# A change to a kernel

A Trainium2 kernel in raw Bass. Each change is traced through the code before it is run; then its result is given, and at the end why.

## The inputs

The reference program's inputs, by name, type and shape:

~~~text
x: float32 [64, 32, 256]
ctx_1024: float32 [64, 257, 256]
mask_Bx1xSxS2_bf0: bool [64, 1, 32, 257]
L0_xattn_q_w: float32 [256, 256]
L0_xattn_q_b: float32 [256]
L0_xattn_k_w: float32 [256, 256]
L0_xattn_k_b: float32 [256]
L0_xattn_v_w: float32 [256, 256]
L0_xattn_v_b: float32 [256]
L0_xattn_o_w: float32 [256, 256]
L0_xattn_o_b: float32 [256]
L0_attn_Wq: float32 [256, 256]
L0_attn_bq: float32 [256]
L0_attn_Wk: float32 [256, 256]
L0_attn_bk: float32 [256]
L0_attn_Wv: float32 [256, 256]
L0_attn_bv: float32 [256]
L0_attn_Wo: float32 [256, 256]
L0_attn_bo: float32 [256]
L0_ffn_weight: float8_e4m3fn [256, 256]
L0_ffn_weight_scale: float32 []
L0_ffn_bias: float32 [256]
L1_xattn_w_q: float32 [256, 256]
L1_xattn_b_q: float32 [256]
L1_xattn_w_k: float32 [256, 256]
L1_xattn_b_k: float32 [256]
L1_xattn_w_v: float32 [256, 256]
L1_xattn_b_v: float32 [256]
L1_xattn_w_o: float32 [256, 256]
L1_xattn_b_o: float32 [256]
L1_attn_gate_w1: float32 [256, 64]
L1_attn_gate_b1: float32 [64]
L1_attn_gate_w2: float32 [64, 32]
L1_attn_gate_b2: float32 [32]
L1_attn_U_w: float32 [256, 32]
L1_attn_V_w: float32 [256, 32]
L1_attn_conv_w: float32 [256, 3]
L1_attn_out_w: float32 [32, 256]
L1_attn_out_b: float32 [256]
L1_ffn_router_w: float32 [256, 8]
L1_ffn_router_b: float32 [8]
L1_ffn_sw1: float32 [256, 512]
L1_ffn_sb1: float32 [512]
L1_ffn_sw2: float32 [512, 256]
L1_ffn_sb2: float32 [256]
L1_ffn_rw1: float32 [8, 256, 512]
L1_ffn_rb1: float32 [8, 512]
L1_ffn_rw2: float32 [8, 512, 256]
L1_ffn_rb2: float32 [8, 256]
~~~

## The kernel

This version passes the check below. Parts that the changes do not touch are left out, as marked.

~~~python
from contextlib import ExitStack
import numpy as np
import concourse.bass as bass
from concourse import mybir
F32 = mybir.dt.float32
F32R = mybir.dt.float32r
BF16 = mybir.dt.bfloat16
I32 = mybir.dt.int32
U8 = mybir.dt.uint8
FP8 = mybir.dt.float8e4
ALU = mybir.AluOpType
ACT = mybir.ActivationFunctionType
AX = mybir.AxisListType
B, S, D = 64, 32, 256
SK = 257
SP = SK + SK % 2
P = 128
NT = B * S // P
# ... lines 19 to 24 stand in the diff
U = 4
R, GH = 32, 64
E, HID = 8, 512
# ... lines 28 to 35 left out
def build(nc, a):
    with ExitStack() as ctx:
        def sb(name, shape, dt=F32):
            return ctx.enter_context(nc.sbuf_tensor(name, shape, dt))
        def sem(name):
            return ctx.enter_context(nc.semaphore(name))
        x1_weights = ctx.enter_context(ExitStack())
        def x1_sb(name, shape, dt=F32):
            return x1_weights.enter_context(nc.sbuf_tensor(name, shape, dt, side="right"))
        class Scratch(ExitStack):
            def __call__(self, name, shape, dt=F32):
                return self.enter_context(nc.sbuf_tensor(name, shape, dt))
        psum = ctx.enter_context(nc.psum_tensor("psum", [P, 8, 512], F32))
        x = sb("x", [P, NT, D])
        ln_mv = sb("ln_mv", [P, NT, 2])
        ln_rstd = sb("ln_rstd", [P, NT])
# ... lines 52 to 58 stand in the diff
        consts_cast = sem("consts_cast")
        x_tiles = a["x"].rearrange("(t p) c -> p t c", p=P)
        out_tiles = a["out"].rearrange("(t p) c -> p t c", p=P)
        x_stats = sem("x_stats")
        chain = sem("chain")
        chained = [0]
        passed = {}
        def hold(eng, semaphore, count):
            if eng not in passed:
                passed[eng] = sem(f"passed_{len(passed)}")
            eng.wait_ge(semaphore, count)
            eng.sem_inc(passed[eng], 1)
        def link(dve, ins, n=1):
# ... lines 72 to 89 left out
        def dve_rstd(dve, n):
            dve.wait_ge(sqrt_ready, layers.index(n) + 1)
            r, s = ln_rstd[:, :], ln_tmp[:, 1, :]
            link(dve, nc.vector.reciprocal(r, ln_tmp[:, 0, :]))
            link(dve, nc.vector.scalar_tensor_tensor(out=s, in0=ln_mv[:, :, 1], scalar=eps[:, 0:1], in1=r,
                                                     op0=ALU.add, op1=ALU.mult))
            link(dve, nc.vector.tensor_tensor(s, s, r, ALU.mult))
            link(dve, nc.vector.tensor_scalar(s, s, -0.5, 1.5, ALU.mult, ALU.add))
            ins = nc.vector.tensor_tensor(r, r, s, ALU.mult)
            ins.then_inc(rstd_ready, 1)
            dve.wait_ge(rstd_ready, layers.index(n) + 1)
        def dve_normalise(t, out):
            return nc.vector.tensor_scalar(out, x[:, t, :], ln_mv[:, t, 0:1], ln_rstd[:, bass.ds(t, 1)],
                                           ALU.subtract, ALU.mult)
        class Small:
            def __init__(self, name, cross):
                self.name, self.cross = name, cross
        sm_xn = sb("sm_xn", [P, U, D])
# ... lines 108 to 352 stand in the diff
        def pool_bias(pool, norm_ready, x_biased, bias_ready, b_o):
            pool.wait_ge(bias_ready, 1)
# ... lines 355 to 375 stand in the diff
        f8_w = sb("f8_w", [P, KC, D], BF16)
        f8 = {s: sem(f"ffn0_{s}") for s in (
# ... lines 378 to 441 left out
                    nc.gpsimd.tensor_tensor(x[:, t, :], x[:, t, :], f8_bias[:], ALU.add).then_inc(f8["x_biased"], 1)
# ... lines 443 to 460 left out
        def ffn_scalar(act):
            act_sqrt(act, "ffn0")
            act.wait_ge(f8["shift_ready"], 1)
            def normalise(i):
                for u in range(U):
                    t = U * i + u
                    nc.scalar.activation(f8_xn[:, i % 2, u, :], x[:, t, :], ACT.Identity, bias=f8_shift[:, t:t + 1],
                                         scale=ln_rstd[:, t:t + 1]).then_inc(f8["norm_ready"], 1)
# ... lines 469 to 506 left out
            nc.vector.tensor_tensor(x1_bo[:], bank(0, 0)[:, 0:D], x1_bo[:], ALU.add).then_inc(x1["bias_ready"], 1)
# ... lines 508 to 630 left out
            def scores(t, par, b):
                for m in range(KC):
                    kv_taken(pe, place(f"k{m}", b), t - (b == 0))
                if b == 0:
                    pe.wait_ge(x1["q_spread"], t + 1)
                if not (isinstance(t, int) and t + b == 0):
                    pe.wait_ge(x1["max_ready"], J * t + G * b)
                for m in range(KC):
                    for half in range(2):
                        j = 2 * m + half
                        for rg in range(G):
                            rows = slice(32 * rg, 32 * rg + 32)
                            mm = nc.tensor.matmul(psum[S * j:S * (j + 1), 2 + rg, 0:SK], x1_qs[rows, par, half, m, b * S:(b + 1) * S],
                                                  x1_k[rows, b % 2, m, 0:SK], start=True, stop=True, skip_group_check=True)
                mm.then_inc(x1["scores_done"], 1)
# ... lines 646 to 763 left out
                        nc.vector.tensor_tensor(rinv, rinv, x1_void[:], ALU.add).then_inc(x1["rinv_ready"], 1)
# ... lines 765 to 784 left out
                        nc.vector.tensor_copy(x1_pT[:, c].rearrange("p r k s -> p (r k s)"), psum[:, 6, :]).then_inc(x1["pT_ready"], 1)
# ... lines 786 to 880 left out
                    nc.vector.tensor_tensor(x[:, U * i + u, :], bank(u, 0)[:, 0:D], x[:, U * i + u, :], ALU.add).then_inc(mx["x_updated"], 1)
# ... lines 882 to 884 left out
        def mix_tensor(pe):
# ... lines 886 to 894 left out
            for i in range(ROUNDS):
# ... lines 896 to 913 left out
                for u in range(U):
                    nc.tensor.matmul(bank(u, 0)[:, 0:D], mx_glob[on_u, u * P:(u + 1) * P], mx_wo[on_u, :], start=False, stop=True,
                                     skip_group_check=True).then_inc(mx["out_done"], 1)
        def mix_scalar(act):
# ... lines 918 to 920 left out
            def take(i):
                for u in range(U):
                    act.wait_ge(mx["xT_done"], U * i + (u // 2 + 1) * 2)
                    for j, (s0, s1) in enumerate(((0, S - 1), (0, S), (1, S))):
                        src = turned(u).rearrange("p (k b s) -> p k b s", k=KC, b=BT)
                        dst = mx_xT[i % 2][:, j, :, 1 + u * P:1 + (u + 1) * P].rearrange("p k (b s) -> p k b s", b=BT)
                        ins = nc.scalar.activation(dst[:, :, :, s0:s1], src[:, :, :, s0:s1], ACT.Copy)
# ... lines 928 to 942 left out
        me = {s: sem(f"moe1_{s}") for s in (
            "weights_loaded", "experts_loaded", "lT_done", "lT_ready", "logits_read", "exp_ready", "slots_ready", "rows_written", "stored", "mixed")}
        used = {"norm_ready": "norm_ready", "xT_done": "qT_done", "xT_ready": "qT_ready", "up_done": "exponent_ready", "h_ready": "magic_ready", "down_done": "out_done", "acc_ready": "x_updated", "x_biased": "x_biased", "s_biased": "scaled", "s_h_ready": "q_ready", "s_up_done": "amax_ready", "hT_done": "added", "hT_ready": "stats_ready"}
# ... lines 946 to 952 stand in the diff
        row_loaded = [sem(f"moe1_row_loaded{u}") for u in range(SB)]
        y_stored = [sem(f"moe1_y_stored{u}") for u in range(SB)]
        y_loaded = [sem(f"moe1_y_loaded{gr}") for gr in range(NT // TG)]
        me_rows = nc.dram_tensor("moe1_rows", (NT * P, D), F32).ap()
# ... lines 957 to 1013 left out
        def moe_gates(dve):
            wide = [P, NT, E]
# ... lines 1016 to 1030 left out
            nc.vector.tensor_scalar(me_sel[:].rearrange("p e t -> p t e"), me_rank[:], 2.0, None, ALU.is_lt).then_inc(me["sel_ready"], 1)
            for c in range(TOP):
                link(dve, nc.vector.tensor_scalar(me_pick[:, c], me_rank[:], float(c), None, ALU.is_equal))
        def moe_slots(dve):
            ready(dve, "counted", 1)
            wide = [P, E, NT]
            before, count = (counts(k).rearrange("p (e t) -> p e t", e=E) for k in range(2))
# ... lines 1038 to 1052 left out
            nc.vector.tensor_copy(me_low[:], me_part[:]).then_inc(me["low_ready"], 1)
# ... lines 1054 to 1067 left out
            nc.vector.tensor_scalar(me_owner[:], me_owner_f[:], float(E - 1), None, ALU.min).then_inc(me["expert_ready"], 1)
# ... lines 1069 to 1084 left out
            nc.vector.tensor_scalar(me_token[:], me_goal[:], B * S - 1, None, ALU.bitwise_and).then_inc(me["list_ready"], 1)
# ... lines 1086 to 1246 left out
                nc.gpsimd.tensor_tensor(x[:, t, :], x[:, t, :], me_b2[:], ALU.add).then_inc(me["x_biased"], 1)
# ... lines 1248 to 1262 left out
        def moe_sync(sp):
# ... lines 1264 to 1274 left out
            rows = me_rows.rearrange("(t p) c -> p t c", p=P)
# ... lines 1276 to 1281 left out
            for gr in range(NG):
                for c in range(TOP):
                    n = c * NT + TG * gr
                    sp.dma_start(me_got[:, c, TG * gr:TG * (gr + 1), :], outs[:, n:n + TG, :]).then_inc(y_loaded[gr], 16)
            for gr in range(NG):
                sp.wait_ge(me["mixed"], TG * (gr + 1))
                sp.dma_start(out_tiles[:, TG * gr:TG * (gr + 1), :], x[:, TG * gr:TG * (gr + 1), :]).then_inc(me["stored"], 16)
            sp.wait_ge(me["stored"], 16 * NG)
        with Scratch() as scratch:
            for c in smalls:
# ... lines 1292 to 1314 stand in the diff
            f8_qT = scratch("f8_qT", [P, U, KC, P], BF16)
            f8_amax = scratch("f8_amax", [P, U])
# ... lines 1317 to 1409 left out
        block = ctx.enter_context(nc.Block())
        @block.sync
# ... lines 1412 to 1418 stand in the diff
            sp.dma_start(f8_bits[:], a["ffn0_w"]).then_inc(f8["weights_loaded"], 16)
# ... lines 1420 to 1426 stand in the diff
                        sp.dma_start(sm_cT[:, u], a["ctx32"][u]).then_inc(c.ctx_loaded[u], 16)
                    with sp.Fori(1, NT // U) as i:
                        for u in range(U):
                            hold(sp, sm["v_done"], U * (i - 1) + u + 1)
                            sp.dma_start(sm_cT[:, u], a["ctx32"][U * i + u]).then_inc(c.ctx_loaded[u], 16)
            for dst, src in ((x1_wq, "wq"), (x1_wk, "wk"), (x1_wv, "wv"), (x1_wo, "wo"), (x1_bq, "bq"), (x1_bk, "bk"),
                             (x1_bv, "bv"), (x1_bo, "bo")):
                sp.dma_start(dst[:], a[f"xattn1_{src}"]).then_inc(x1["weights_loaded"], 16)
            for dst, src in ((mx_w[:], "w"), (mx_b1[:], "b1"), (mx_w2[:], "w2"), (mx_b2[on_u, :], "b2"), (mx_conv[:], "conv"),
                             (mx_wo[on_u, :], "wo"), (mx_bo[:], "bo"), (mx_keep[on_v, :], "keep")):
                sp.dma_start(dst, a[f"mix1_{src}"]).then_inc(mx["weights_loaded"], 16)
            for dst, src in ((me_ws, "ws"), (me_b1, "b1"), (me_b2, "b2"), (me_rw, "rw"), (me_rb, "rb"), (me_before, "before")):
                sp.dma_start(dst[:], a[f"moe1_{src}"]).then_inc(me["weights_loaded"], 16)
            sp.dma_start(x1_ctx[:], a["ctx"][0]).then_inc(x1["ctx_loaded"], 16)
            sp.dma_start(x1_mask8[:], a["mask"][0]).then_inc(x1["mask_loaded"], 16)
            with sp.Fori(1, NT) as t:
                hold(sp, x1["ctx_split"], t)
                sp.dma_start(x1_ctx[:], a["ctx"][t]).then_inc(x1["ctx_loaded"], 16)
                hold(sp, x1["mask_ready"], 1 + t)
                sp.dma_start(x1_mask8[:], a["mask"][t]).then_inc(x1["mask_loaded"], 16)
            moe_sync(sp)
        @block.tensor
        def _(pe):
# ... lines 1450 to 1456 stand in the diff
            x1q_tensor(pe)
            x1_tensor(pe)
# ... lines 1459 to 1510 left out
                shared_vector(dve, [gr])
                mix_experts(dve, range(TG * gr, TG * (gr + 1)))
# ... lines 1513 to 1522 stand in the diff
            x1_pool_weights(pool)
            x1_context(pool, 0, 0)
            pool_bias(pool, x1["norm_ready"], x1["x_biased"], x1["bias_ready"], x1_bo[:])
# ... lines 1526 to 1528 left out
def layout(inputs):
    f = {k: np.asarray(v) for k, v in inputs.items()}
# ... lines 1531 to 1539 stand in the diff
    pairs = np.concatenate([ctx, ctx[..., 2 * SK - SP:SK]], axis=-1)
    order = [b for _ in range(2) for b in range(BT) for _ in range(2)]
# ... lines 1542 to 1547 left out
    for name, q, k, v, o, perm in (
# ... lines 1549 to 1553 left out
        else:
# ... lines 1555 to 1563 stand in the diff
    out["ffn0_bias"] = wide(f["L0_ffn_bias"])
    by_lane = np.array([P * m + 32 * rg + DH * half + d for m in range(2) for half in range(2) for rg in range(G) for d in range(DH)])
# ... lines 1566 to 1598 left out
    out["moe1_count"] = np.stack([np.triu(np.ones((P, P), np.float32), 1), np.ones((P, P), np.float32)], axis=1)
# ... lines 1600 to 1606 stand in the diff
    out["rope_sin"] = np.concatenate([-np.sin(ang), np.sin(ang)], 1).astype(np.float32)
# ... lines 1608 to 1627 left out
~~~

## The check

Each version is built for the chip and then run in the instruction-level simulator with its race detector on. The run must end, and the outputs must be finite and agree with the reference within bounds. A version can fail by a data race, a semaphore race, a deadlock, NaN or inf, wrong values, a read of memory that it has not written, or a refusal by the build. The simulator fills memory that was never written with NaN and refuses most reads of bytes that still belong to an earlier tile.

## Change 1, to the kernel above

~~~diff
--- before.py
+++ after.py
@@ -19,6 +19,7 @@
 BT = P // S
 H, DH = 16, 16
 G = H // BT
+DO = DH + 1
 L = BT
 LAST = 32
 KC = D // P
@@ -52,7 +53,6 @@
         ln_tmp = sb("ln_tmp", [P, 2, NT])
         ident = sb("ident", [P, P])
         eps = sb("eps", [P, 1])
-        head_scale = sb("head_scale", [P, L])
         bn_out = sb("bn_out", [P, NT, 6])
         x_loaded = [sem(f"x_loaded{i}") for i in range(NT // U)]
         consts_loaded = sem("consts_loaded")
@@ -108,245 +108,237 @@
         rope_cos = sb("rope_cos", [P, DH])
         rope_sin = sb("rope_sin", [P, DH])
         ident_b = sb("ident_b", [P, P], BF16)
+        bias_rows = sb("bias_rows", [P, 1])
+        bias_pick = sb("bias_pick", [P, P], BF16)
+        sm_shift = sb("sm_shift", [P, NT])
         causal = sb("causal", [P, S])
         causal_b = sb("causal_b", [P, S], BF16)
         sm = {s: sem(f"small_{s}") for s in (
-            "norm_ready", "xT_done", "xT_ready", "biased", "qk_done", "v_done", "v_ready", "rope_parts", "rope_ready", "qkT_done",
-            "kbd_ready", "qT_ready", "scores_done", "max_ready", "shifted", "exp_ready", "sum_ready", "rinv_ready", "p_scaled",
-            "pT_ready", "pv_done", "heads_ready", "oT_done", "oT_ready", "out_done", "x_biased", "x_updated", "stats_ready")}
+            "bias_split", "shift_ready", "norm_ready", "xT_done", "xT_ready", "qk_done", "v_done", "v_ready", "rope_parts", "q_roped", "k_roped",
+            "qT_ready", "kT_ready", "scores_done", "max_ready", "shifted", "exp_ready", "pT_ready", "pv_done", "rinv_ready",
+            "o_ready", "oT_done", "oT_ready", "out_done", "x_biased", "x_updated", "stats_ready")}
         smalls = []
         for name, cross in (("xattn0", True), ("attn0", False)):
             c = Small(name, cross)
             c.before = len(smalls) * NT
             c.weights_loaded, c.bias_product = sem(f"{name}_weights_loaded"), sem(f"{name}_bias_product")
-            c.bias_ready = sem(f"{name}_bias_ready")
+            c.bias_ready, c.qk_bias_loaded = sem(f"{name}_bias_ready"), sem(f"{name}_qk_bias_loaded")
             c.ctx_loaded = [sem(f"{name}_ctx_loaded{u}") for u in range(U if cross else 0)]
             smalls.append(c)
         small = {c.name: c for c in smalls}
         sm_zeroed = sem("small_zeroed")
+        XT, V, QK, SC, O, OUT = 0, 1, 2, 4, 6, 7
         def bank(u, k):
             return psum[:, 2 * u + k, :]
-        def steps(eng, step):
-            for s in range(U):
-                step(lambda d: (s - d, (s - d) % U), lambda d: s - d >= 0)
-            with eng.Fori(1, NT // U) as i:
-                for u in range(U):
-                    step(lambda d: (U * i + u - d, (u - d) % U), lambda d: True)
-            for s in range(NT, NT + U):
-                step(lambda d: (s - d, (s - d) % U), lambda d: s - d < NT)
+        def steps(depth, step):
+            for s in range(NT + depth):
+                step(lambda d: (s - d, (s - d) % U), lambda d: 0 <= s - d < NT)
+        def strip(b):
+            return slice(S * b, S * b + S)
         def small_tensor(pe, c):
-            pe.wait_ge(c.weights_loaded, 16 * 5)
-            for k in range(KC):
-                mm = nc.tensor.matmul(bank(0, 0)[:, 0:D], c.b_v[:, k, :], c.w_o[:, k, :], start=(k == 0), stop=(k == KC - 1))
-            mm.then_inc(c.bias_product, 1)
-            pe.wait_ge(c.bias_ready, 1)
             first = c.before
             kv = sm_cT if c.cross else sm_xT
-            def scores(u):
-                for r in range(2):
-                    nc.tensor.matmul(bank(u, r)[:, 0:D], ident_b[:], causal_b[:].unsqueeze(1).broadcast_to([P, D // S, S]),
-                                     start=True, stop=False, skip_group_check=True)
-                for k in range(KC):
-                    for b in range(BT):
-                        for r in range(2):
-                            rows = slice(64 * r, 64 * r + 64)
-                            mm = nc.tensor.matmul(bank(u, r)[b * S:(b + 1) * S, k * P:(k + 1) * P], sm_qT[rows, u, k, b * S:(b + 1) * S],
-                                                  sm_kbd[rows, u, k, b, :], start=False, stop=(k == KC - 1), skip_group_check=True)
-                return mm
+            pe.wait_ge(c.weights_loaded, 16 * 4)
+            for k in range(KC):
+                mm = nc.tensor.matmul(psum[:, OUT, 0:D], c.b_v[:, k, :], c.w_o[:, k, :], start=(k == 0), stop=(k == KC - 1))
+            mm.then_inc(c.bias_product, 1)
             def step(n, live):
+                if live(0):
+                    t, u = n(0)
+                    pe.wait_ge(sm["norm_ready"], first + t + 1)
+                    if t > 0:
+                        pe.wait_ge(sm["xT_ready"], first + t)
+                    for k in range(KC):
+                        mm = nc.tensor.transpose(psum[:, XT, k * P:(k + 1) * P], sm_xn[:, u, k * P:(k + 1) * P], ident[:])
+                    mm.then_inc(sm["xT_done"], 1)
+                if live(3):
+                    t, u = n(3)
+                    pe.wait_ge(sm["pT_ready"], first + t + 1)
+                    pe.wait_ge(sm["v_ready"], first + t + 1)
+                    if t > 0:
+                        pe.wait_ge(sm["o_ready"], first + t)
+                    for h in range(H):
+                        for b in range(BT):
+                            mm = nc.tensor.matmul(psum[strip(b), O, h * DO:(h + 1) * DO], sm_pT[strip(b), u, h * S:(h + 1) * S],
+                                                  sm_v[strip(b), u, h, :], start=True, stop=True, skip_group_check=True)
+                    mm.then_inc(sm["pv_done"], 1)
                 if live(4):
                     t, u = n(4)
-                    pe.wait_ge(sm["heads_ready"], first + t + 1)
-                    for k in range(BT // 2):
-                        mm = nc.tensor.transpose(bank(u, 0)[:, k * P:(k + 1) * P],
-                                                 sm_o[:, u, k * 2 * G:(k + 1) * 2 * G, :].rearrange("p j d -> p (j d)"), ident[:])
+                    pe.wait_ge(sm["o_ready"], first + t + 1)
+                    if t > 0:
+                        pe.wait_ge(sm["x_updated"], first + t)
+                    else:
+                        pe.wait_ge(c.bias_ready, 1)
+                    for k in range(KC):
+                        mm = nc.tensor.transpose(psum[:, OUT, k * P:(k + 1) * P], sm_o[:, u, k * P:(k + 1) * P], ident[:])
                     mm.then_inc(sm["oT_done"], 1)
-                if live(2):
-                    t, u = n(2)
-                    pe.wait_ge(sm["rope_ready"], first + t + 1)
-                    pe.wait_ge(sm["v_ready"], first + t + 1)
-                    for s in range(2):
-                        for k in range(KC):
-                            mm = nc.tensor.transpose(bank(u, 1 - s)[:, k * P:(k + 1) * P],
-                                                     sm_qk[:, u, s, k * P:(k + 1) * P], ident[:])
-                    mm.then_inc(sm["qkT_done"], 1)
-                if live(1):
-                    t, u = n(1)
+                if live(0):
+                    t, u = n(0)
                     pe.wait_ge(sm["xT_ready"], first + t + 1)
-                    if not (isinstance(t, int) and t < U):
-                        pe.wait_ge(sm["x_updated"], first + t - U + 1)
+                    if t > 1:
+                        pe.wait_ge(sm["rope_parts"], 3 * (first + t - 1))
                     if c.cross:
                         pe.wait_ge(c.ctx_loaded[u], 16 // U * (t - u) + 16)
                     for s in range(2):
                         for k in range(KC):
-                            mm = nc.tensor.matmul(bank(u, 1)[:, s * D:(s + 1) * D], (kv if s else sm_xT)[:, u, k, :],
-                                                  c.w_qkv[:, k, s * D:(s + 1) * D],
-                                                  start=(k == 0), stop=(k == KC - 1), skip_group_check=True)
-                    mm.then_inc(sm["qk_done"], 1)
+                            nc.tensor.matmul(psum[:, QK + t % 2, s * D:(s + 1) * D], (kv if s else sm_xT)[:, u, k, :],
+                                             c.w_qkv[:, k, s * D:(s + 1) * D], start=(s + k == 0), stop=False, skip_group_check=True)
+                    if t == 0:
+                        pe.wait_ge(sm["bias_split"], 6 * smalls.index(c) + 6)
+                    nc.tensor.matmul(psum[:, QK + t % 2, :], bias_pick[:], c.b_parts[:], start=False, stop=True,
+                                     skip_group_check=True).then_inc(sm["qk_done"], 1)
+                if live(0):
+                    t, u = n(0)
+                    if t > 0:
+                        pe.wait_ge(sm["v_ready"], first + t)
+                    for k in range(KC):
+                        mm = nc.tensor.matmul(psum[:, V, 0:D], kv[:, u, k, :], c.w_qkv[:, k, 2 * D:3 * D],
+                                              start=(k == 0), stop=(k == KC - 1))
+                    mm.then_inc(sm["v_done"], 1)
                 if live(1):
                     t, u = n(1)
-                    for k in range(KC):
-                        mm = nc.tensor.matmul(bank(u, 0)[:, 0:D], kv[:, u, k, :], c.w_qkv[:, k, 2 * D:3 * D],
-                                              start=(k == 0), stop=(k == KC - 1))
-                    mm.then_inc(sm["v_done"], 1)
-                if live(2):
-                    t, u = n(2)
                     pe.wait_ge(sm["qT_ready"], first + t + 1)
-                    pe.wait_ge(sm["kbd_ready"], first + t + 1)
-                    scores(u).then_inc(sm["scores_done"], 1)
+                    pe.wait_ge(sm["kT_ready"], first + t + 1)
+                    if t > 1:
+                        pe.wait_ge(sm["shifted"], first + t - 1)
+                    nc.tensor.matmul(psum[:, SC + t % 2, :], ident_b[:], causal_b[:].unsqueeze(1).broadcast_to([P, H, S]),
+                                     start=True, stop=False, skip_group_check=True)
+                    for i in range(H // 2):
+                        for b in range(BT):
+                            mm = nc.tensor.matmul(psum[strip(b), SC + t % 2, i * 2 * S:(i + 1) * 2 * S],
+                                                  sm_qT[strip(b), u, i * S:(i + 1) * S], sm_kT[strip(b), u, i * 2 * S:(i + 1) * 2 * S],
+                                                  start=False, stop=True, skip_group_check=True)
+                    mm.then_inc(sm["scores_done"], 1)
                 if live(4):
                     t, u = n(4)
                     pe.wait_ge(sm["oT_ready"], first + t + 1)
                     for k in range(KC):
-                        mm = nc.tensor.matmul(bank(u, 1)[:, 0:D], sm_oT[:, u, k, :, :].rearrange("p b s -> p (b s)"), c.w_o[:, k, :],
+                        mm = nc.tensor.matmul(psum[:, OUT, D:2 * D], sm_oT[:, u, k, :], c.w_o[:, k, :],
                                               start=(k == 0), stop=(k == KC - 1))
                     mm.then_inc(sm["out_done"], 1)
-                if live(3):
-                    t, u = n(3)
-                    pe.wait_ge(sm["pT_ready"], first + t + 1)
-                    for gp in range(G):
-                        g = gp // 2 + 2 * (gp % 2)
-                        mm = nc.tensor.matmul(bank(u, gp // 2)[:, (gp % 2) * D:(gp % 2 + 1) * D], sm_pT[:, u, gp * L:(gp + 1) * L, :].rearrange("p l q -> p (l q)"),
-                                              sm_vbd[:, u, g, :, :], start=True, stop=True, skip_group_check=True)
-                    mm.then_inc(sm["pv_done"], 1)
-                if live(0):
-                    t, u = n(0)
-                    pe.wait_ge(sm["norm_ready"], first + t + 1)
-                    for k in range(KC):
-                        mm = nc.tensor.transpose(bank(u, 0)[:, k * P:(k + 1) * P], sm_xn[:, u, k * P:(k + 1) * P], ident[:])
-                    mm.then_inc(sm["xT_done"], 1)
-            steps(pe, step)
+            steps(4, step)
         def small_scalar(act, c):
-            act.wait_ge(sm_zeroed, 1)
             act_sqrt(act, c.name)
             nc.scalar.preload_act_table(ACT.Exp)
             first = c.before
+            act.wait_ge(sm_zeroed, 2)
+            act.wait_ge(sm["shift_ready"], smalls.index(c) + 1)
+            def step(n, live):
+                if live(0):
+                    t, u = n(0)
+                    if t >= U:
+                        act.wait_ge(sm["xT_done"], first + t - U + 1)
+                    nc.scalar.activation(sm_xn[:, u, :], x[:, t, :], ACT.Identity, bias=sm_shift[:, t:t + 1],
+                                         scale=ln_rstd[:, t:t + 1]).then_inc(sm["norm_ready"], 1)
+                if live(0):
+                    t, u = n(0)
+                    act.wait_ge(sm["xT_done"], first + t + 1)
+                    if t >= U:
+                        act.wait_ge(sm["v_done"], first + t - U + 1)
+                    nc.scalar.activation(sm_xT[:, u, :, :].rearrange("p k s -> p (k s)"), psum[:, XT, 0:D],
+                                         ACT.Copy).then_inc(sm["xT_ready"], 1)
+                if live(1):
+                    t, u = n(1)
+                    act.wait_ge(sm["v_done"], first + t + 1)
+                    if t >= U:
+                        act.wait_ge(sm["pv_done"], first + t - U + 1)
+                    nc.scalar.activation(sm_v[:, u, :, 0:DH], psum[:, V, 0:D].rearrange("p (h d) -> p h d", d=DH),
+                                         ACT.Copy).then_inc(sm["v_ready"], 1)
+                if live(4):
+                    t, u = n(4)
+                    act.wait_ge(sm["oT_done"], first + t + 1)
+                    if t >= U:
+                        act.wait_ge(sm["out_done"], first + t - U + 1)
+                    nc.scalar.activation(sm_oT[:, u, :, :].rearrange("p k s -> p (k s)"), psum[:, OUT, 0:D],
+                                         ACT.Copy).then_inc(sm["oT_ready"], 1)
+                if live(2):
+                    t, u = n(2)
+                    act.wait_ge(sm["shifted"], first + t + 1)
+                    nc.scalar.activation(sm_p[:, u, :], sm_p[:, u, :], ACT.Exp, scale=DH ** -0.5).then_inc(sm["exp_ready"], 1)
+            steps(4, step)
+        def small_vector(dve, c):
+            dve_rstd(dve, c.name)
+            nc.vector.scalar_tensor_tensor(out=sm_shift[:], in0=ln_mv[:, :, 0], scalar=-1.0, in1=ln_rstd[:], op0=ALU.mult,
+                                           op1=ALU.mult).then_inc(sm["shift_ready"], 1)
+            dve.wait_ge(c.bias_product, 1)
+            dve.wait_ge(c.weights_loaded, 16 * 4)
+            nc.vector.tensor_tensor(c.b_o[:], psum[:, OUT, 0:D], c.b_o[:], ALU.add).then_inc(c.bias_ready, 1)
+            dve.wait_ge(sm_zeroed, 2)
+            first = c.before
+            heads = lambda v: v.rearrange("p (h d) -> p h d", d=DH)
             def step(n, live):
                 if live(4):
                     t, u = n(4)
-                    act.wait_ge(sm["oT_done"], first + t + 1)
-                    spread_heads(nc.scalar.copy, bank(u, 0), sm_oT[:, u, :, :, :]).then_inc(sm["oT_ready"], 1)
-                if live(2):
-                    t, u = n(2)
-                    act.wait_ge(sm["qkT_done"], first + t + 1)
-                    nc.scalar.activation(sm_qT[:, u, :, :].rearrange("p k s -> p (k s)"), bank(u, 1)[:, 0:D],
-                                         ACT.Copy).then_inc(sm["qT_ready"], 1)
+                    dve.wait_ge(sm["rinv_ready"], first + t + 1)
+                    if t >= U:
+                        dve.wait_ge(sm["oT_done"], first + t - U + 1)
+                    nc.vector.tensor_tensor(heads(sm_o[:, u, :]), psum[:, O, 0:H * DO].rearrange("p (h d) -> p h d", d=DO)[:, :, 0:DH],
+                                            sm_rinv[:, u, :].unsqueeze(2).broadcast_to([P, H, DH]), ALU.mult).then_inc(sm["o_ready"], 1)
+                if live(5):
+                    t, u = n(5)
+                    dve.wait_ge(sm["out_done"], first + t + 1)
+                    dve.wait_ge(sm["x_biased"], first + t + 1)
+                    nc.vector.tensor_tensor(x[:, t, :], psum[:, OUT, D:2 * D], x[:, t, :], ALU.add).then_inc(sm["x_updated"], 1)
+                if live(6):
+                    t, u = n(6)
+                    row_stats(dve, t, sm["x_updated"], first + t + 1, sm["stats_ready"])
                 if live(1):
                     t, u = n(1)
-                    act.wait_ge(sm["v_done"], first + t + 1)
-                    for b in range(BT):
-                        rows = slice(b * S, (b + 1) * S)
-                        ins = nc.scalar.copy(sm_vbd[rows, u, :, b, :], bank(u, 0)[rows, 0:D].rearrange("p (g c) -> p g c", g=G))
-                    ins.then_inc(sm["v_ready"], 1)
-                if live(3):
-                    t, u = n(3)
-                    act.wait_ge(sm["pv_done"], first + t + 1)
-                    take_heads(psum[:, 2 * u:2 * u + 2, :],
-                               sm_o[:, u, :, :].rearrange("p (b g) d -> p g b d", b=BT)).then_inc(sm["heads_ready"], 1)
-                if live(0):
-                    t, u = n(0)
-                    act.wait_ge(sm["xT_done"], first + t + 1)
-                    nc.scalar.activation(sm_xT[:, u, :, :].rearrange("p k s -> p (k s)"), bank(u, 0)[:, 0:D],
-                                         ACT.Copy).then_inc(sm["xT_ready"], 1)
-                if live(2):
-                    t, u = n(2)
-                    act.wait_ge(sm["shifted"], first + t + 1)
-                    v = sm_p[:, u, :, :].rearrange("p j s -> p (j s)")
-                    nc.scalar.activation(v, v, ACT.Exp).then_inc(sm["exp_ready"], 1)
-            steps(act, step)
-        def take_heads(src, dst):
-            for l in range(L):
-                q = slice(S * l, S * l + S)
-                v = src[q].rearrange("p k (j l d) -> p l (k j) d", l=L, d=DH)[:, l]
-                ins = nc.scalar.copy(dst[q], v.rearrange("p (g b) d -> p g b d", g=G))
-            return ins
-        def spread_heads(copy, src, dst):
-            for r in range(2):
-                for rb in range(2):
-                    v = src[64 * rb:64 * rb + 64, 0:D].rearrange("p (bb j r q) -> p r bb j q", bb=BT // 2, j=L // 2, r=2)[:, r]
-                    w = dst[64 * r:64 * r + 64].rearrange("p j (bb rb) q -> p rb bb j q", rb=2)[:, rb]
-                    ins = copy(w, v)
-            return ins
-        def small_vector(dve, c):
-            dve.wait_ge(c.weights_loaded, 16 * 5)
-            dve.wait_ge(c.bias_product, 1)
-            nc.vector.tensor_tensor(c.b_o[:], bank(0, 0)[:, 0:D], c.b_o[:], ALU.add).then_inc(c.bias_ready, 1)
-            dve_rstd(dve, c.name)
-            first = c.before
-            def step(n, live):
-                if live(0):
-                    t, u = n(0)
-                    dve_normalise(t, sm_xn[:, u, :]).then_inc(sm["norm_ready"], 1)
-                if live(2):
-                    t, u = n(2)
-                    dve.wait_ge(sm["qkT_done"], first + t + 1)
-                    for k in range(KC):
-                        ins = spread_keys(nc.vector, sm_kbd[:, u, k, :, :], bank(u, 0)[:, k * P:(k + 1) * P])
-                    ins.then_inc(sm["kbd_ready"], 1)
-                if live(3):
-                    t, u = n(3)
-                    dve.wait_ge(sm["exp_ready"], first + t + 1)
-                    nc.vector.tensor_reduce(sm_sum[:, u, :], sm_p[:, u, :, :], AX.X, ALU.add).then_inc(sm["sum_ready"], 1)
-                    dve.wait_ge(sm["sum_ready"], first + t + 1)
-                    nc.vector.reciprocal(sm_rinv[:, u, :], sm_sum[:, u, :]).then_inc(sm["rinv_ready"], 1)
-                if live(1):
-                    t, u = n(1)
-                    dve.wait_ge(sm["qk_done"], first + t + 1)
-                    qk = sm_qk[:, u, :, :].rearrange("p s c -> p (s c)")
-                    nc.vector.tensor_tensor(qk, bank(u, 1), c.b_qk[:], ALU.add).then_inc(sm["biased"], 1)
-                    dve.wait_ge(sm["biased"], first + t + 1)
-                    qk3 = sm_qk[:, u, :, :].rearrange("p s (h d) -> p (s h) d", d=DH)
-                    cs3 = sm_cosd[:].rearrange("p s (h d) -> p (s h) d", d=DH)
-                    sn3 = sm_sind[:].rearrange("p s (h d) -> p (s h) d", d=DH)
-                    wide = [P, 2 * H, DH]
-                    half = [P, 2 * H, DH // 2]
-                    nc.vector.tensor_tensor(cs3, qk3, rope_cos[:].unsqueeze(1).broadcast_to(wide), ALU.mult).then_inc(sm["rope_parts"], 1)
-                    nc.vector.tensor_tensor(sn3[:, :, 0:8], qk3[:, :, 8:16],
-                                            rope_sin[:, 0:8].unsqueeze(1).broadcast_to(half), ALU.mult).then_inc(sm["rope_parts"], 1)
-                    nc.vector.tensor_tensor(sn3[:, :, 8:16], qk3[:, :, 0:8],
-                                            rope_sin[:, 8:16].unsqueeze(1).broadcast_to(half), ALU.mult).then_inc(sm["rope_parts"], 1)
-                    dve.wait_ge(sm["rope_parts"], 3 * (first + t + 1))
-                    nc.vector.tensor_tensor(qk, cs3, sn3, ALU.add).then_inc(sm["rope_ready"], 1)
-                if live(3):
-                    t, u = n(3)
-                    dve.wait_ge(sm["p_scaled"], first + t + 1)
-                    nc.vector.transpose(sm_pT[:, u, :, :].rearrange("p j q -> p (j q)"),
-                                        sm_p[:, u, :, :].rearrange("p j s -> p (j s)")).then_inc(sm["pT_ready"], 1)
-                if live(4):
-                    t, u = n(4)
-                    dve.wait_ge(sm["out_done"], first + t + 1)
-                    dve.wait_ge(sm["x_biased"], first + t + 1)
-                    nc.vector.tensor_tensor(x[:, t, :], bank(u, 1)[:, 0:D], x[:, t, :], ALU.add).then_inc(sm["x_updated"], 1)
-                if live(4):
-                    t, u = n(4)
-                    row_stats(dve, t, sm["x_updated"], first + t + 1, sm["stats_ready"])
+                    dve.wait_ge(sm["k_roped"], first + t + 1)
+                    if t >= U:
+                        dve.wait_ge(sm["scores_done"], first + t - U + 1)
+                    nc.vector.transpose(sm_kT[:, u, :], sm_k[:, t % 2, :, :, :].rearrange("p i r d -> p (i r d)")).then_inc(sm["kT_ready"], 1)
                 if live(2):
                     t, u = n(2)
                     dve.wait_ge(sm["scores_done"], first + t + 1)
-                    sc = psum[:, 2 * u:2 * u + 2, 0:D].rearrange("p r (j s) -> p r j s", s=S)
-                    top = sm_max[:, u, :].rearrange("p (r j) -> p r j", r=2)
-                    nc.vector.tensor_reduce(top, sc, AX.X, ALU.max).then_inc(sm["max_ready"], 1)
+                    nc.vector.tensor_reduce(sm_max[:, u, :], psum[:, SC + t % 2, :].rearrange("p (h s) -> p h s", s=S), AX.X,
+                                            ALU.max).then_inc(sm["max_ready"], 1)
+                if live(3):
+                    t, u = n(3)
+                    dve.wait_ge(sm["pv_done"], first + t + 1)
+                    nc.vector.reciprocal(sm_rinv[:, u, :], psum[:, O, DH:H * DO:DO]).then_inc(sm["rinv_ready"], 1)
+                if live(1):
+                    t, u = n(1)
+                    dve.wait_ge(sm["rope_parts"], 3 * (first + t + 1))
+                    nc.vector.tensor_tensor(sm_q[:, t % 2, :], sm_cosd[:, t % 2, 0, :], sm_sind[:, t % 2, 0, :],
+                                            ALU.add).then_inc(sm["q_roped"], 1)
+                if live(1):
+                    t, u = n(1)
+                    dve.wait_ge(sm["q_roped"], first + t + 1)
+                    nc.vector.transpose(sm_qT[:, u, :], sm_q[:, t % 2, :]).then_inc(sm["qT_ready"], 1)
+                if live(2):
+                    t, u = n(2)
                     dve.wait_ge(sm["max_ready"], first + t + 1)
-                    nc.vector.tensor_tensor(sm_p[:, u, :, :].rearrange("p (r j) s -> p r j s", r=2), sc,
-                                            top.unsqueeze(3).broadcast_to([P, 2, BT * G // 2, S]),
-                                            ALU.subtract).then_inc(sm["shifted"], 1)
-            steps(dve, step)
+                    nc.vector.tensor_tensor(sm_p[:, u, :].rearrange("p (h s) -> p h s", s=S),
+                                            psum[:, SC + t % 2, :].rearrange("p (h s) -> p h s", s=S),
+                                            sm_max[:, u, :].unsqueeze(2).broadcast_to([P, H, S]), ALU.subtract).then_inc(sm["shifted"], 1)
+                if live(0):
+                    t, u = n(0)
+                    dve.wait_ge(sm["qk_done"], first + t + 1)
+                    qk = heads(psum[:, QK + t % 2, :])
+                    cs = heads(sm_cosd[:, t % 2, :, :].rearrange("p s c -> p (s c)"))
+                    sn = heads(sm_sind[:, t % 2, :, :].rearrange("p s c -> p (s c)"))
+                    half = [P, 2 * H, DH // 2]
+                    nc.vector.tensor_tensor(sn[:, :, 0:8], qk[:, :, 8:16], rope_sin[:, 0:8].unsqueeze(1).broadcast_to(half),
+                                            ALU.mult).then_inc(sm["rope_parts"], 1)
+                    nc.vector.tensor_tensor(sn[:, :, 8:16], qk[:, :, 0:8], rope_sin[:, 8:16].unsqueeze(1).broadcast_to(half),
+                                            ALU.mult).then_inc(sm["rope_parts"], 1)
+                    nc.vector.tensor_tensor(cs, qk, rope_cos[:].unsqueeze(1).broadcast_to([P, 2 * H, DH]),
+                                            ALU.mult).then_inc(sm["rope_parts"], 1)
+                if live(0):
+                    t, u = n(0)
+                    pair = lambda v: v.rearrange("p (i r d) -> p i r d", r=2, d=DH)
+                    dve.wait_ge(sm["rope_parts"], 3 * (first + t + 1))
+                    nc.vector.tensor_tensor(sm_k[:, t % 2, :, 0:4:3, :], pair(sm_cosd[:, t % 2, 1, :]), pair(sm_sind[:, t % 2, 1, :]),
+                                            ALU.add).then_inc(sm["k_roped"], 1)
+                if live(2):
+                    t, u = n(2)
+                    dve.wait_ge(sm["exp_ready"], first + t + 1)
+                    if t >= U:
+                        dve.wait_ge(sm["pv_done"], first + t - U + 1)
+                    nc.vector.transpose(sm_pT[:, u, :], sm_p[:, u, :]).then_inc(sm["pT_ready"], 1)
+            steps(6, step)
             dve.wait_ge(sm["stats_ready"], 1 + first + NT)
-        def spread_keys(eng, dst, src):
-            return eng.tensor_tensor(
-                dst.rearrange("p b (l q) -> p b l q", l=L),
-                src.rearrange("p (b q) -> p b q", b=BT).unsqueeze(2).broadcast_to([P, BT, L, S]),
-                head_scale[:].unsqueeze(1).unsqueeze(3).broadcast_to([P, BT, L, S]), ALU.mult)
-        def pick_heads(src, rinv, dst):
-            for l in range(L):
-                q = slice(S * l, S * l + S)
-                v = src[q].rearrange("p k (j l d) -> p l (k j) d", l=L, d=DH)[:, l]
-                r = rinv[q].unsqueeze(2).broadcast_to([S, rinv.shape[1], DH])
-                o = dst[q]
-                if len(o.shape) == 4:
-                    v, r = (z.rearrange("p (g b) d -> p g b d", g=G) for z in (v, r))
-                ins = nc.vector.tensor_tensor(o, v, r, ALU.mult)
-            return ins
         def row_stats(dve, t, updated, count, stats):
             hold(dve, updated, count)
             nc.vector.bn_stats(bn_out[:, t, :], x[:, t, :]).then_inc(stats, 1)
@@ -355,21 +347,26 @@
             with pool.Fori(0, NT) as t:
                 pool.wait_ge(norm_ready, t + 1)
                 nc.gpsimd.tensor_tensor(x[:, t, :], x[:, t, :], b_o, ALU.add).then_inc(x_biased, 1)
+        def small_bias(pool, c):
+            def split(ins):
+                ins.then_inc(sm["bias_split"], 1)
+                split.count += 1
+                pool.wait_ge(sm["bias_split"], split.count)
+            split.count = 6 * smalls.index(c)
+            low = slice(2 * S, P)
+            pool.wait_ge(c.qk_bias_loaded, 16)
+            split(nc.gpsimd.tensor_copy(c.b_parts[:], c.b_qk[:]))
+            split(nc.gpsimd.tensor_tensor(c.b_qk[:], c.b_qk[:], c.b_parts[:], ALU.subtract))
+            split(nc.gpsimd.tensor_copy(c.b_parts[S:2 * S, :], c.b_qk[S:2 * S, :]))
+            split(nc.gpsimd.tensor_copy(c.b_parts[low, :], c.b_qk[low, :]))
+            split(nc.gpsimd.tensor_tensor(c.b_qk[low, :], c.b_qk[low, :], c.b_parts[low, :], ALU.subtract))
+            split(nc.gpsimd.tensor_copy(c.b_parts[low, :], c.b_qk[low, :]))
         def small_pool(pool, c):
             first = c.before
             pool.wait_ge(c.bias_ready, 1)
-            def step(n, live):
-                if live(0):
-                    t, u = n(0)
-                    pool.wait_ge(sm["norm_ready"], first + t + 1)
-                    nc.gpsimd.tensor_tensor(x[:, t, :], x[:, t, :], c.b_o[:], ALU.add).then_inc(sm["x_biased"], 1)
-                if live(3):
-                    t, u = n(3)
-                    pool.wait_ge(sm["rinv_ready"], first + t + 1)
-                    nc.gpsimd.tensor_tensor(sm_p[:, u, :, :], sm_p[:, u, :, :],
-                                            sm_rinv[:, u, :].unsqueeze(2).broadcast_to([P, BT * G, S]),
-                                            ALU.mult).then_inc(sm["p_scaled"], 1)
-            steps(pool, step)
+            for t in range(NT):
+                pool.wait_ge(sm["norm_ready"], first + t + 1)
+                nc.gpsimd.tensor_tensor(x[:, t, :], x[:, t, :], c.b_o[:], ALU.add).then_inc(sm["x_biased"], 1)
         f8_bias = sb("f8_bias", [P, D])
         f8_ws = sb("f8_ws", [P, 1])
         f8_bits = sb("f8_bits", [P, KC * D], U8)
@@ -946,7 +943,7 @@
         me.update({s: f8[was] for s, was in used.items()})
         later = {"sT_done": "xT_done", "sT_ready": "xT_ready", "y_done": "out_done", "y_ready": "x_updated"}
         me.update({s: mx[was] for s, was in later.items()})
-        early = {"low_ready": "xT_done", "high_ready": "xT_ready", "here_ready": "biased", "place_ready": "qk_done", "listed": "v_done", "list_ready": "v_ready", "counted": "rope_ready", "sel_ready": "max_ready", "expert_ready": "exp_ready", "logits_done": "scores_done"}
+        early = {"low_ready": "xT_done", "high_ready": "xT_ready", "here_ready": "q_roped", "place_ready": "qk_done", "listed": "v_done", "list_ready": "v_ready", "counted": "k_roped", "sel_ready": "max_ready", "expert_ready": "exp_ready", "logits_done": "scores_done"}
         me.update({s: sm[was] for s, was in early.items()})
         def ready(eng, name, n):
             eng.wait_ge(me[name], (NT if name in used or name in later else 2 * NT if name in early else 0) + n)
@@ -1292,23 +1289,24 @@
                 c.w_qkv = scratch(f"{c.name}_w_qkv", [P, KC, 3 * D])
                 c.w_o = scratch(f"{c.name}_w_o", [P, KC, D])
                 c.b_qk = scratch(f"{c.name}_b_qk", [P, 2 * D])
+                c.b_parts = scratch(f"{c.name}_b_parts", [P, 2 * D], BF16)
                 c.b_v = scratch(f"{c.name}_b_v", [P, KC, P])
                 c.b_o = scratch(f"{c.name}_b_o", [P, D])
             sm_xT = scratch("sm_xT", [P, U, KC, P])
             sm_cT = scratch("sm_cT", [P, U, KC, P])
-            sm_qk = scratch("sm_qk", [P, U, 2, D])
-            sm_cosd = scratch("sm_cosd", [P, 2, D])
-            sm_sind = scratch("sm_sind", [P, 2, D])
-            sm_vbd = scratch("sm_vbd", [P, U, G, BT, 64])
-            sm_kbd = scratch("sm_kbd", [P, U, KC, BT, P])
-            sm_qT = scratch("sm_qT", [P, U, KC, P])
-            sm_p = scratch("sm_p", [P, U, BT * G, S])
-            sm_max = scratch("sm_max", [P, U, BT * G])
-            sm_sum = scratch("sm_sum", [P, U, BT * G])
-            sm_rinv = scratch("sm_rinv", [P, U, BT * G])
-            sm_pT = scratch("sm_pT", [P, U, BT * G, S])
-            sm_o = scratch("sm_o", [P, U, BT * G, DH])
-            sm_oT = scratch("sm_oT", [P, U, KC, BT, S])
+            sm_cosd = scratch("sm_cosd", [P, 2, 2, D])
+            sm_sind = scratch("sm_sind", [P, 2, 2, D])
+            sm_q = scratch("sm_q", [P, 2, D])
+            sm_k = scratch("sm_k", [P, 2, H // 2, 4, DH])
+            sm_qT = scratch("sm_qT", [P, U, D])
+            sm_kT = scratch("sm_kT", [P, U, 2 * D])
+            sm_v = scratch("sm_v", [P, U, H, DO])
+            sm_p = scratch("sm_p", [P, U, H * S])
+            sm_max = scratch("sm_max", [P, U, H])
+            sm_rinv = scratch("sm_rinv", [P, U, H])
+            sm_pT = scratch("sm_pT", [P, U, H * S])
+            sm_o = scratch("sm_o", [P, U, D])
+            sm_oT = scratch("sm_oT", [P, U, KC, P])
             f8_xn = scratch("f8_xn", [P, 2, U, D])
             f8_magic = scratch("f8_magic", [P, U, D])
             f8_q = scratch("f8_q", [P, U, D], BF16)
@@ -1412,7 +1410,7 @@
         def _(sp):
             for i in range(NT // U):
                 sp.dma_start(x[:, U * i:U * (i + 1), :], x_tiles[:, U * i:U * (i + 1), :]).then_inc(x_loaded[i], 16)
-            for dst, src in ((ident, "ident"), (eps, "eps"), (head_scale, "head_scale"), (rope_cos, "rope_cos"),
+            for dst, src in ((ident, "ident"), (eps, "eps"), (bias_rows, "bias_rows"), (rope_cos, "rope_cos"),
                              (rope_sin, "rope_sin"), (causal, "causal"),
                              (row_pick, "row_pick"), (half_scale, "half_scale")):
                 sp.dma_start(dst[:], a[src]).then_inc(consts_loaded, 16)
@@ -1420,7 +1418,8 @@
             sp.dma_start(f8_ws[:], a["ffn0_ws"]).then_inc(f8["weights_loaded"], 16)
             sp.dma_start(f8_bias[:], a["ffn0_bias"]).then_inc(f8["weights_loaded"], 16)
             for c in smalls:
-                for w, dst in (("w_qkv", c.w_qkv), ("w_o", c.w_o), ("b_qk", c.b_qk), ("b_v", c.b_v), ("b_o", c.b_o)):
+                sp.dma_start(c.b_qk[:], a[f"{c.name}_b_qk"]).then_inc(c.qk_bias_loaded, 16)
+                for w, dst in (("w_qkv", c.w_qkv), ("w_o", c.w_o), ("b_v", c.b_v), ("b_o", c.b_o)):
                     sp.dma_start(dst[:], a[f"{c.name}_{w}"]).then_inc(c.weights_loaded, 16)
                 if c.cross:
                     for u in range(U):
@@ -1450,7 +1449,7 @@
             for s in (x1["xT_done"],):
                 pe.sem_inc(s, 1)
             pe.wait_ge(consts_loaded, 16 * 8)
-            pe.wait_ge(consts_cast, 2)
+            pe.wait_ge(consts_cast, 3)
             small_tensor(pe, small["xattn0"])
             small_tensor(pe, small["attn0"])
             ffn_tensor(pe)
@@ -1513,10 +1512,14 @@
         @block.gpsimd
         def _(pool):
             pool.sem_inc(x1["mask_ready"], 1)
-            nc.gpsimd.memset(sm_vbd[:], 0.0).then_inc(sm_zeroed, 1)
+            nc.gpsimd.memset(sm_k[:], 0.0).then_inc(sm_zeroed, 1)
+            nc.gpsimd.memset(sm_v[:], 1.0).then_inc(sm_zeroed, 1)
             pool.wait_ge(consts_loaded, 16 * 8)
             nc.gpsimd.tensor_copy(ident_b[:], ident[:]).then_inc(consts_cast, 1)
             nc.gpsimd.tensor_copy(causal_b[:], causal[:]).then_inc(consts_cast, 1)
+            nc.gpsimd.tensor_copy(bias_pick[:], bias_rows[:].broadcast_to([P, P])).then_inc(consts_cast, 1)
+            for c in smalls:
+                small_bias(pool, c)
             for c in smalls:
                 small_pool(pool, c)
             ffn_pool(pool)
@@ -1531,9 +1534,6 @@
     out = {}
     rows = lambda w: np.ascontiguousarray(w.reshape(KC, P, -1).transpose(1, 0, 2))
     wide = lambda v: np.ascontiguousarray(np.broadcast_to(v.reshape(1, -1), (P, v.size)))
-    heads = lambda w, order=range(G): np.ascontiguousarray(
-        w.reshape(G, 2, 2, DH, -1)[list(order)].transpose(2, 0, 3, 1, 4).reshape(P, KC, -1))
-    parity = [g for r in range(2) for g in range(r, G, 2)]
     half = np.array([h * DH + d for h in range(H) for d in list(range(0, DH, 2)) + list(range(1, DH, 2))])
     out["x"] = f["x"].reshape(B * S, D)
     ctx = f["ctx_1024"].reshape(NT, BT, SK, KC, P).transpose(0, 4, 3, 1, 2)
@@ -1555,9 +1555,9 @@
             w = [f[f"L0_attn_W{n}"] for n in (q, k, v, o)]
             b = [f[f"L0_attn_b{n}"] for n in (q, k, v, o)]
         out[f"{name}_w_qkv"] = rows(np.concatenate([w[0][:, perm], w[1][:, perm], w[2]], axis=1))
-        out[f"{name}_w_o"] = heads(w[3], parity)
+        out[f"{name}_w_o"] = rows(w[3])
         out[f"{name}_b_qk"] = wide(np.concatenate([b[0][perm], b[1][perm]]))
-        out[f"{name}_b_v"] = np.ascontiguousarray(np.broadcast_to(heads(b[2], parity), (P, KC, P)))
+        out[f"{name}_b_v"] = np.ascontiguousarray(np.broadcast_to(b[2].reshape(KC, P).T[:, :, None], (P, KC, P)))
         out[f"{name}_b_o"] = wide(b[3])
     out["ffn0_w"] = rows(f["L0_ffn_weight"].view(np.uint8).T).reshape(P, KC * D)
     out["ffn0_ws"] = np.ascontiguousarray(np.broadcast_to(f["L0_ffn_weight_scale"].reshape(1, 1), (P, 1)))
@@ -1600,7 +1600,7 @@
     p = np.arange(P)
     out["ident"] = np.eye(P, dtype=np.float32)
     out["eps"] = np.full((P, 1), EPS, np.float32)
-    out["head_scale"] = (((p[:, None] // DH) % L == np.arange(L)[None]) * DH ** -0.5).astype(np.float32)
+    out["bias_rows"] = (p[:, None] % S + (p[:, None] >= 3 * S) == 0).astype(np.float32)
     freqs = 1.0 / 10000.0 ** (np.arange(DH // 2) / (DH // 2))
     ang = (p % S)[:, None] * freqs[None]
     out["rope_cos"] = np.concatenate([np.cos(ang), np.cos(ang)], 1).astype(np.float32)
~~~

### Trace

1. Inventory, in diff order.
- `DO = 17`; `head_scale` goes; `bias_rows`, `bias_pick` (bf16) and `sm_shift` come.
- The `sm` semaphore names change; each small layer gains `qk_bias_loaded`.
- PSUM becomes fixed banks: XT 0, V 1, QK 2/3, SC 4/5, O 6, OUT 7.
- `steps` is now fully unrolled with a depth.
- `small_tensor`, `small_scalar` and `small_vector` are rewritten.
- New `small_bias` on gpsimd; `small_pool` becomes a plain loop.
- The `early` aliases are renamed.
- Scratch tensors change: `sm_q`, `sm_k`, `sm_kT`, `sm_v`, `b_parts`.
- SP sends `b_qk` on its own semaphore. PE waits `consts_cast` 3.
- Pool memsets `sm_k` and `sm_v`, makes a third cast, then runs `small_bias` for both layers before any `small_pool`.
- The host layout of `w_o`, `b_v` and `bias_rows` changes.

2. Scores algebra. `sm_k[:, t % 2, :, 0:4:3, :]` fills slots 0 and 3 of four 16-wide slots; slots 1 and 2 keep the memset zero. The 32x32 block transpose gives columns 0:32 with head 2i in rows 0..15, and columns 32:64 with head 2i+1 in rows 16..31. `sm_qT` block i holds head 2i in rows 0..15 and 2i+1 in rows 16..31. A K=32 product of 32x64 is therefore two separate heads. Output strip b sits in quadrant b, so the four row tiles write different quadrants of one bank. The Trainium skill's PSUM page reports the row-tile collision for one bank and quadrant, which this avoids.

3. Bias rows. `p % 32 + (p >= 96) == 0` holds for p = 0, 32, 64. `small_bias` puts the bf16 part in row 0, the residual's bf16 in row 32 and the second residual's in row 64. The pick matrix sums the three. In QK, only `s + k == 0` has start=True; s=1, k=0 finds its bits clear and overwrites. Each split waits its own count: 1..6 for xattn0, 7..12 for attn0. PE waits 6, then 12. The values are right.

4. V and the denominator. `sm_v` is memset to 1.0 over 17 columns and columns 0:16 are overwritten, so column 16 gives the row sum. ACT and DVE both wait `sm_zeroed` 2, and there are two memsets. The O bank uses 16*17 = 272 columns, under 512. The reciprocal reads `DH:H * DO:DO`, i.e. 16, 33, ..., 271, which is 16 values. Good.

5. Does the new Pool order have a source for every wait? Pool's program is: memsets, casts, `small_bias(xattn0)`, `small_bias(attn0)`, `small_pool(xattn0)`, `small_pool(attn0)`. The second call runs `pool.wait_ge(c.qk_bias_loaded, 16)` on attn0's semaphore. Its only increment is SP's `sp.dma_start(c.b_qk[:], ...)` inside `for c in smalls:`, in the attn0 trip.

6. When does SP reach the attn0 trip? In the xattn0 trip, `if c.cross:` issues contexts 0..3 and then `with sp.Fori(1, NT // U) as i:` holds on `sm["v_done"]` at `U * (i - 1) + u + 1`. NT = 64*32/128 = 16, so i = 1..3: the holds need v_done 1, 2, ..., 12. The printed indentation puts that Fori inside the cross branch, hence before attn0's `b_qk` load. SP needs v_done 12 first.

7. Can PE reach v_done 12 with Pool stopped in `small_bias(attn0)`? PE steps s = 0..4 run V for t = 0..4 if DVE and ACT follow, giving v_done 5. At s = 4, live(4) has t = 0: it waits `o_ready` 1 and `c.bias_ready` 1. Bias_ready comes from DVE out of the bias product and `weights_loaded` 64, neither needing anything from Pool past its casts. Transposes and the out matmul run, and out_done = 1.

8. Step s = 5 on PE: live(0) transposes t = 5, live(3) handles t = 2, then live(4) has t = 1 and takes `pe.wait_ge(sm["x_updated"], first + t)`, i.e. x_updated >= 1. The V matmul for t = 5 stands later in that same step. So v_done stays 5.

9. Who raises x_updated to 1? DVE's live(5) at s = 5, t = 0, after `dve.wait_ge(sm["x_biased"], first + t + 1)`. X_biased comes only from `small_pool(xattn0)`, which Pool has not begun. The cycle is: Pool waits attn0 `qk_bias_loaded`; SP waits v_done 6 (i = 2, u = 1); PE waits x_updated 1; DVE waits x_biased 1; Pool supplies that. Could an initial increment relieve it? The printed PE preset line touches only `x1["xT_done"]`, and Pool's preset only `x1["mask_ready"]`. No printed line supplies any of the four.

10. Does the passing version share this? There Pool went straight to `small_pool(xattn0)`, waiting only on xattn0's `bias_ready`, so it needed nothing from SP's second trip. The cycle is new and depends on no timing.

11. Remaining place: the turn between layers. After xattn0's last out matmul PE waits only attn0's `weights_loaded` before writing `psum[:, OUT, 0:D]` for the bias product. DVE's read of `psum[:, OUT, D:2 * D]` for t = 15 may still run; PE last waited x_updated 15, not 16. The columns differ but the bank and quadrants are the same, which the Trainium skill's PSUM page calls a collision. Previously the product used bank 0, whose last reader PE had waited for. This is a second fault, but it lies after tile 15, beyond the point where execution stops.

12. Other slot reuse: sm_xn waits `xT_done` t-3, sm_xT waits `v_done`, sm_v and sm_pT wait `pv_done`, and QK waits `rope_parts` 3*(t-1). These close.

13. Weighing: the four-engine wait cycle is certain on every schedule and is met around tile 1 of the first small layer. The bank-7 conflict would come only at the layer change. Forecast: a deadlock, with PE at x_updated 1, DVE at x_biased 1, Pool at attn0 qk_bias_loaded and SP at v_done 6.

Verdict before the run: it deadlocks (chance of passing: 3 in 100).

### Result

The version deadlocked.

~~~text
DeadlockException: Deadlock detected!
simulate(): machine quiescent with 19 timeline(s) still parked — deadlock:
  core 0 I-13810: parked on SemWait { wait: SyncWait { sync_type: semaphore, id: 132, ant_name: Some("small_oT_done"), wait_mode: sem_ge_imm, wait_value: Some(2), wait_reg: None }, receive_overhead_ns: 8 }
  core 0 I-15123: parked on SemWait { wait: SyncWait { sync_type: semaphore, id: 135, ant_name: Some("small_x_biased"), wait_mode: sem_ge_imm, wait_value: Some(1), wait_reg: None }, receive_overhead_ns: 7 }
  core 0 I-18608: parked on SemWait { wait: SyncWait { sync_type: semaphore, id: 149, ant_name: Some("attn0_qk_bias_loaded"), wait_mode: sem_ge_imm, wait_value: Some(16), wait_reg: None }, receive_overhead_ns: 35 }
[cut]
~~~

## Trying a fix

Steps 5 to 9 found it: `attn0_qk_bias_loaded` 16 is Pool's wait, `small_x_biased` 1 DVE's, `small_oT_done` 2 ScalarE's; the cut message hides PE and SP. Sending both `b_qk` loads before SP's context loop breaks the cycle. Step 11's bank-7 slip gets its `x_updated` wait.

~~~diff
--- before.py
+++ after.py
@@ -140,4 +140,6 @@
             kv = sm_cT if c.cross else sm_xT
             pe.wait_ge(c.weights_loaded, 16 * 4)
+            if first > 0:
+                pe.wait_ge(sm["x_updated"], first)
             for k in range(KC):
                 mm = nc.tensor.matmul(psum[:, OUT, 0:D], c.b_v[:, k, :], c.w_o[:, k, :], start=(k == 0), stop=(k == KC - 1))
@@ -1420,4 +1422,5 @@
             for c in smalls:
                 sp.dma_start(c.b_qk[:], a[f"{c.name}_b_qk"]).then_inc(c.qk_bias_loaded, 16)
+            for c in smalls:
                 for w, dst in (("w_qkv", c.w_qkv), ("w_o", c.w_o), ("b_v", c.b_v), ("b_o", c.b_o)):
                     sp.dma_start(dst[:], a[f"{c.name}_{w}"]).then_inc(c.weights_loaded, 16)
~~~

Both bias loads now precede every `v_done` hold, so Pool can finish both splits and start `small_pool(xattn0)`. All counts stay as they were. The new wait for `x_updated` 16 is met by DVE's last xattn0 update, which needs nothing from attn0's bias product. The remaining risk is a fault in the layers after tile 0 that the deadlock hid, especially in left-out lines or the renamed semaphores; the printed waits appear to close. Chance of passing: 82 in 100.

The patched version passed the check.

The run confirms that the two hunks together pass, on the simulator and not on a chip. Neither hunk was tested alone, so the race of step 11 was never shown. The added wait can only hold PE back, so the end of the deadlock is owed to the moved loads. The patch cures the cycle and gives up one overlap: attn0's bias product now follows xattn0's last update of `x`. Another place to mend is Pool, where `small_bias(attn0)` could come after `small_pool(xattn0)`.

## Why change 1 failed

The deciding rule comes from the code: the increment that each wait still needs lies behind another wait of the cycle. Before the change `b_qk` counted in `weights_loaded`, for which PE and DVE waited at the start of each layer. Pool had no wait on attn0's loads, so its bias additions for xattn0 ran on. The Trainium skill's page on debugging hangs names unsatisfiable semaphore waits, so a chip would hang too (not run).

The trace in hindsight. Steps 5 to 9 decided it, and they hold.

Step 10 has one false detail: "waiting only on xattn0's `bias_ready`". The old `small_pool` also waited on `norm_ready` and `rinv_ready`. Neither needs SP's second trip, so the step's conclusion stands.

Step 11's second fault was not reached in the failing run. The patched version orders it with `pe.wait_ge(sm["x_updated"], first)`, which waits for 16 there. Step 9 took it that no left-out line raises any of the four counts. The message bears that out for `small_x_biased` and `attn0_qk_bias_loaded`; the waits of PE and SP are not printed in it.

To carry over. When setup for a later layer is hoisted in front of an engine's work for the current one, find where the feeding queue issues that setup's load, and check that no wait ahead of it needs the postponed work.
